# A change to a kernel

A Trainium2 kernel in Tile. Each change is traced through the code before it is run; then its result is given, and at the end why.

## The inputs

The reference program's inputs, by name, type and shape:

~~~text
L0_attn_x: float32 [2, 4096, 256]
L0_attn_sin: float32 [1024, 16]
L0_attn_cos: float32 [1024, 16]
L0_attn_decay: float32 [16, 2, 1]
L0_attn_Wq: float32 [256, 256]
L0_attn_Wv: float32 [256, 256]
L0_attn_Wo: float32 [256, 256]
L0_attn_Wg: float32 [256, 256]
L0_attn_ln_g: float32 [256]
L0_attn_ln_b: float32 [256]
L0_ffn_gate_W: float32 [256, 8]
L0_ffn_W1: float32 [8, 256, 512]
L0_ffn_b1: float32 [8, 512]
L0_ffn_W2: float32 [8, 512, 256]
L0_ffn_b2: float32 [8, 256]
~~~

## The kernel

This version passes the check below.

~~~python
from contextlib import ExitStack
import concourse.bass as bass
import concourse.tile as tile
from concourse import mybir
from concourse.bass import ds, ts
from concourse.masks import make_identity
from concourse._compat import with_exitstack
FP = mybir.dt.float32
I32 = mybir.dt.int32
AF = mybir.ActivationFunctionType
ALU = mybir.AluOpType
AX = mybir.AxisListType
P = 128
TB = 512
NT = TB // P
SL = 256
EPS = 1e-5
FEW = 5
LAG = 1
ENG = mybir.EngineType
IN_ORDER = {ENG.PE, ENG.DVE, ENG.Activation, ENG.SP}
SYNC = mybir.DependencyInfo(mybir.DependencyClass.Sync, mybir.DependencyReason.DATA)
GROUPS = (13, 3)
@with_exitstack
def kernel_body(
    ctx: ExitStack,
    tc: tile.TileContext,
    x: bass.AP,
    decay: bass.AP,
    wqT: bass.AP,
    wvT: bass.AP,
    wgT: bass.AP,
    woT: bass.AP,
    ln_g: bass.AP,
    ln_b: bass.AP,
    gate_w: bass.AP,
    w1: bass.AP,
    b1: bass.AP,
    w2: bass.AP,
    b2: bass.AP,
    out: bass.AP,
):
    nc = tc.nc
    B, L, D = x.shape
    H = decay.shape[0]
    E, _, F = w1.shape
    NC = D // P
    NF = F // P
    NB = B * L // TB
    BPS = L // TB
    DH = D // H
    assert sum(GROUPS) == NB
    xb = x.rearrange("b (n t p) d -> (b n) p t d", t=NT, p=P)
    ob = out.rearrange("b (n t p) d -> (b n) p t d", t=NT, p=P)
    const = ctx.enter_context(tc.tile_pool(name="const", bufs=1))
    ctx.enter_context(tc.manual_schedule(engines=IN_ORDER))
    work = ctx.enter_context(tc.tile_pool(name="work", bufs=2))
    small = ctx.enter_context(tc.tile_pool(name="small", bufs=2))
    slot = ctx.enter_context(tc.tile_pool(name="slot", bufs=2))
    ROW = D + 8
    KEPT = NC * F + D + NF + 1
    dram = ctx.enter_context(tc.tile_pool(name="dram", bufs=1, space=bass.MemoryType.DRAM))
    ps_a = ctx.enter_context(tc.tile_pool(name="ps_a", bufs=3, space=bass.MemoryType.PSUM))
    ps_y = ctx.enter_context(tc.tile_pool(name="ps_y", bufs=2, space=bass.MemoryType.PSUM))
    ps_s = ctx.enter_context(tc.tile_pool(name="ps_s", bufs=3, space=bass.MemoryType.PSUM))
    lam_col = const.tile([P, NC], FP, tag="lam_col", name="lam_col")
    x_tiles = {}
    def load_x(i):
        t = work.tile([P, NT, D], FP, tag="x", name=f"x_{i}", bufs=3)
        nc.sync.dma_start(out=t, in_=xb[i])
        x_tiles[i] = t
    def load_square(name, w):
        t = const.tile([P, NC, D], FP, tag=name, name=name)
        nc.scalar.dma_start(out=t, in_=w.rearrange("(c p) o -> p c o", p=P))
        return t
    load_x(0)
    lam_row = const.tile([1, H], FP, tag="lam_row", name="lam_row")
    nc.scalar.dma_start(out=lam_row, in_=decay[:, 1, :].rearrange("h x -> x h"))
    wv_sb = load_square("wv_sb", wvT)
    wg_sb = load_square("wg_sb", wgT)
    wq_sb = load_square("wq_sb", wqT)
    lng_sb = const.tile([P, NC], FP, tag="lng", name="lng_sb")
    nc.scalar.dma_start(out=lng_sb, in_=ln_g)
    lnb_sb = const.tile([P, NC], FP, tag="lnb", name="lnb_sb")
    nc.scalar.dma_start(out=lnb_sb, in_=ln_b)
    wo_sb = load_square("wo_sb", woT)
    gw_sb = const.tile([P, NC, E], FP, tag="gw", name="gw_sb")
    nc.scalar.dma_start(out=gw_sb, in_=gate_w.rearrange("(c p) e -> p c e", p=P))
    ident = const.tile([P, P], FP, tag="ident", name="ident")
    make_identity(nc, ident)
    ones = const.tile([P, P], FP, tag="ones", name="ones")
    nc.vector.memset(ones, 1.0)
    tri = const.tile([P, P], FP, tag="tri", name="tri")
    nc.gpsimd.affine_select(
        out=tri, in_=ones, compare_op=ALU.is_gt, fill=0.0, base=0,
        pattern=[[1, P]], channel_multiplier=-1,
    )
    half_neg = const.tile([P, NT, 1], FP, tag="half_neg", name="half_neg")
    nc.vector.memset(half_neg, -0.5)
    rank_sb = const.tile([P, NT, E], FP, tag="rank", name="rank_sb")
    for e in range(E):
        nc.vector.memset(rank_sb[:, :, e : e + 1], float(E - e))
    load_x(1)
    load_x(2)
    kept = const.tile([P, E, KEPT], FP, tag="kept", name="kept")
    w2_sb = const.tile([P, E, NF, D], FP, tag="w2_sb", name="w2_sb")
    for e in range(E):
        nc.vector.memset(kept[:, e, KEPT - 1 :], float(E - e))
    def keep(e, after):
        dma = nc.sync.dma_start(
            out=w2_sb[:, e, :, :], in_=w2[e].rearrange("(c p) d -> p c d", p=P)
        )
        if after is not None:
            tc.add_manual_dep(dma.ins, after, SYNC, reason="not all at once")
        at = 0
        for src, n in (
            (w1[e].rearrange("(c p) f -> p c f", p=P), NC),
            (b2[e : e + 1].partition_broadcast(P), 1),
            (b1[:, ts(e, NF)].unsqueeze(1), 1),
        ):
            size = n * src.shape[-1]
            nc.sync.dma_start(
                out=kept[:, e, at : at + size].rearrange("p (c f) -> p c f", c=n), in_=src
            )
            at += size
    nc.vector.tensor_scalar_mul(lng_sb, lng_sb, 0.5)
    nc.vector.tensor_scalar_mul(lnb_sb, lnb_sb, 0.5)
    MAXS = 21
    m_tab = const.tile([1, MAXS, E], FP, tag="m_tab", name="m_tab")
    nc.gpsimd.iota(m_tab, [[1, MAXS], [0, E]], base=0, channel_multiplier=0,
                   allow_small_or_imprecise_dtypes=True)
    e_tab = const.tile([1, MAXS, E], FP, tag="e_tab", name="e_tab")
    nc.gpsimd.iota(e_tab, [[0, MAXS], [1, E]], base=0, channel_multiplier=0,
                   allow_small_or_imprecise_dtypes=True)
    m_rows = const.tile([1, 4, E], FP, tag="m_rows", name="m_rows")
    nc.vector.tensor_scalar_mul(m_rows, m_tab[:, :4, :], float(SL))
    NONE = 2 * TB * max(GROUPS)
    zeros = const.tile([P, 1, D], FP, tag="zeros", name="zeros")
    nc.gpsimd.memset(zeros, 0.0)
    none = const.tile([P, 2 * E - 1, ROW - D], FP, tag="none", name="none")
    nc.gpsimd.iota(none, [[P, 2 * E - 1], [0, ROW - D]], base=NONE, channel_multiplier=1,
                   allow_small_or_imprecise_dtypes=True)
    nc.gpsimd.memset(none[:, :, 1:2], 0.0)
    def put_none(rows, k, n):
        rows = rows.rearrange("(n p) d -> p n d", p=P)
        return (
            nc.gpsimd.dma_start(out=rows[:, :, :D], in_=zeros.broadcast_to([P, n, D])),
            nc.gpsimd.dma_start(out=rows[:, :, D:], in_=none[:, k : k + n, :]),
        )
    no_rows = dram.tile([E * P, ROW], FP, tag="no_rows", name="no_rows")
    put_none(no_rows, 0, E)
    number = const.tile([P, NT, ROW - D], FP, tag="number", name="number")
    nc.gpsimd.iota(number, [[2 * P, NT], [0, ROW - D]], base=0, channel_multiplier=2,
                   allow_small_or_imprecise_dtypes=True)
    class Group:
        def __init__(self, k, n_blocks):
            self.k, self.n_blocks = k, n_blocks
            self.full = max(0, 4 * n_blocks - 7)
            self.rest = 8 * n_blocks + 7 - 2 * self.full
            assert self.rest <= MAXS
            self.cap = n_blocks * TB + P
            self.dump = E * self.cap
            rows = self.dump + (E - 1) * P
            self.xs = dram.tile([rows, ROW], FP, tag=f"xs_{k}", name=f"xs_{k}")
            self.ys = dram.tile(
                [NONE + (2 * E - 1) * P, D], FP, tag=f"ys_{k}", name=f"ys_{k}"
            )
            self.first = const.tile([P, E], FP, tag=f"first_{k}", name=f"first_{k}")
            nc.gpsimd.iota(self.first, [[self.cap, E]], base=0, channel_multiplier=0,
                           allow_small_or_imprecise_dtypes=True)
            self.base = self.first
            self.taken = const.tile([1, E], FP, tag=f"taken_{k}", name=f"taken_{k}")
            nc.vector.memset(self.taken, 0.0)
            self.filled = []
            self.stored = []
            self.dumps = const.tile([1, MAXS, 1], FP, tag=f"dumps_{k}", name=f"dumps_{k}")
            nc.vector.tensor_scalar(
                self.dumps, m_tab[:, :, 0:1], float(E - 1 - self.rest), 0.0, ALU.add, ALU.max
            )
            nc.vector.tensor_scalar(
                self.dumps, self.dumps, float(P), float(self.dump), ALU.mult, ALU.add
            )
            self.off = const.tile([1, MAXS, E], FP, tag=f"off_{k}", name=f"off_{k}")
            nc.vector.scalar_tensor_tensor(
                self.off, m_tab, float(P), self.dumps.broadcast_to([1, MAXS, E]),
                ALU.mult, ALU.subtract,
            )
        def put(self, dma):
            key = f"xs_{self.k}"
            tc.declare_no_dep(dma.ins, group=key, reason="rows of their own")
            tc.add_to_no_dep_group(key, dma.ins)
            self.filled.append(dma.ins.name)
        def put_none(self, row, e):
            self.put(nc.gpsimd.dma_start(out=self.xs[ds(row, P), :], in_=no_rows[ts(e, P), :]))
        def get(self, dma, writers):
            tc.add_to_no_dep_group(f"xs_{self.k}", dma.ins)
            for name in writers:
                tc.add_manual_dep(dma.ins, name, SYNC, reason="rows written before")
        def store(self, dma):
            key = f"ys_{self.k}"
            tc.declare_no_dep(dma.ins, group=key, reason="rows of their own")
            tc.add_to_no_dep_group(key, dma.ins)
            self.stored.append(dma.ins.name)
    groups = [Group(k, n) for k, n in enumerate(GROUPS)]
    for gr in groups:
        for dma in put_none(gr.xs[gr.dump :, :], E, E - 1):
            gr.put(dma)
    place = {}
    for gr in groups:
        for j in range(gr.n_blocks):
            place[len(place)] = (gr, j)
    def rstd_of(var, name):
        n = var.shape[1]
        r = small.tile([P, n, 1], FP, tag="rstd", name=f"rstd_{name}", bufs=4)
        nc.vector.tensor_scalar_add(r, var, EPS)
        nc.gpsimd.tensor_tensor(r, r, half_neg[:, :n, :], ALU.pow)
        return r
    def row_stats(src, name):
        mv = small.tile([P, NT, 2], FP, tag="mv", name=f"mv_{name}")
        for t in range(NT):
            st = small.tile([P, 6], FP, tag="bnst", name=f"bnst_{name}_{t}", bufs=4)
            nc.vector.bn_stats(st, src(t))
            nc.vector.bn_aggr(mv[:, t, :], st)
        return mv
    def normalise(dst, src, mv, r, name):
        less = small.tile([P, 2, 1], FP, tag="less2", name=f"less_{name}")
        nc.vector.scalar_tensor_tensor(
            less, mv[:, 2:, 0:1], -1.0, r[:, 2:, :], ALU.mult, ALU.mult
        )
        for t in range(2):
            nc.vector.tensor_scalar(
                dst[:, t, :], src(t), mv[:, t, 0:1], r[:, t, :], ALU.subtract, ALU.mult
            )
        for t in range(2, NT):
            nc.scalar.activation(
                dst[:, t, :], src(t), AF.Identity, bias=less[:, t - 2, :], scale=r[:, t, :]
            )
    def columns_of(src, dst, name):
        for c in range(NC):
            pt = ps_a.tile([P, TB], FP, tag="pa", name=f"pt_{name}_{c}")
            for t in range(NT):
                nc.tensor.transpose(pt[:, ts(t, P)], src[:, t, ts(c, P)], ident)
            nc.scalar.copy(dst[:, c, :], pt)
    def project(w, xT, o, name):
        ps = ps_a.tile([P, TB], FP, tag="pa", name=name)
        for c in range(NC):
            last = nc.tensor.matmul(
                ps, w[:, c, ts(o, P)], xT[:, c, :], start=(c == 0), stop=(c == NC - 1)
            )
        projected[0] = last.ins.name
        return ps
    projected = [None]
    states = {}
    x1s = {}
    slots = []
    def attention(i):
        x_t = x_tiles.pop(i)
        xT = work.tile([P, NC, TB], FP, tag="xT", name=f"xT_{i}")
        columns_of(x_t, xT, f"x_{i}")
        yield
        state = work.tile([P, NC, TB], FP, tag="state", name=f"state_{i}")
        for o in range(NC):
            v_ps = project(wv_sb, xT, o, f"v_{i}_{o}")
            first = i % BPS == 0
            nc.vector.tensor_tensor_scan(
                state[:, o, :],
                lam_col[:, o : o + 1].broadcast_to([P, TB]),
                v_ps,
                0.0 if first else states[i - 1][:, o, TB - 1 : TB],
                ALU.mult,
                ALU.add,
            )
        states[i] = state
        yield
        gate = work.tile([P, NC, TB], FP, tag="gate", name=f"gate_{i}")
        for o in range(NC):
            g_ps = project(wg_sb, xT, o, f"g_{i}_{o}")
            nc.scalar.activation(gate[:, o, :], g_ps, AF.Tanh, scale=0.5)
            nc.vector.scalar_tensor_tensor(
                gate[:, o, :], gate[:, o, :], 1.0, g_ps, ALU.add, ALU.mult
            )
        yield
        y = work.tile([P, NC, TB], FP, tag="y", name=f"y_{i}", bufs=1)
        for o in range(NC):
            q_ps = project(wq_sb, xT, o, f"q_{i}_{o}")
            nc.vector.tensor_tensor(y[:, o, :], q_ps, state[:, o, :], ALU.mult)
        yield
        yn = work.tile([P, NT, D], FP, tag="y", name=f"yn_{i}", bufs=1)
        yt = []
        for t2 in range(NT // 2):
            pt = ps_y.tile([P, 2, D], FP, tag="py", name=f"yt_{i}_{t2}")
            for u in range(2):
                for c in range(NC):
                    nc.tensor.transpose(
                        pt[:, u, ts(c, P)], y[:, c, ts(2 * t2 + u, P)], ident
                    )
            yt.append(pt)
        mv = row_stats(lambda t: yt[t // 2][:, t % 2, :], f"y{i}")
        r = rstd_of(mv[:, :, 1:2], f"y{i}")
        yield
        normalise(yn, lambda t: yt[t // 2][:, t % 2, :], mv, r, f"y{i}")
        yield
        yg = work.tile([P, NC, TB], FP, tag="yg", name=f"yg_{i}", bufs=1)
        for c in range(NC):
            pt = ps_a.tile([P, TB], FP, tag="pa", name=f"yc_{i}_{c}")
            for t in range(NT):
                nc.tensor.transpose(pt[:, ts(t, P)], yn[:, t, ts(c, P)], ident)
            nc.scalar.activation(
                yg[:, c, :], pt, AF.Identity,
                bias=lnb_sb[:, c : c + 1], scale=lng_sb[:, c : c + 1],
            )
            nc.vector.tensor_tensor(yg[:, c, :], yg[:, c, :], gate[:, c, :], ALU.mult)
        yield
        rr = work.tile([P, NT, ROW], FP, tag="x1", name=f"x1_{i}", bufs=3)
        nc.vector.tensor_scalar_add(rr[:, :, D:], number, float(2 * TB * place[i][1]))
        for t2 in range(NT // 2):
            o_ps = ps_a.tile([P, 2, D], FP, tag="pa", name=f"ao_{i}_{t2}")
            for u in range(2):
                for c in range(NC):
                    nc.tensor.matmul(
                        o_ps[:, u, :], yg[:, c, ts(2 * t2 + u, P)], wo_sb[:, c, :],
                        start=(c == 0), stop=(c == NC - 1),
                    )
            nc.vector.tensor_tensor(
                rr[:, 2 * t2 : 2 * t2 + 2, :D], o_ps, x_t[:, 2 * t2 : 2 * t2 + 2, :], ALU.add
            )
        x1 = rr
        mv = row_stats(lambda t: rr[:, t, :D], f"a{i}")
        r = rstd_of(mv[:, :, 1:2], f"a{i}")
        yield
        normalise(x1[:, :, :D], lambda t: rr[:, t, :D], mv, r, f"a{i}")
        x1s[i] = x1
        yield
        x1T = work.tile([P, NC, TB], FP, tag="x1T", name=f"x1T_{i}", bufs=1)
        columns_of(x1, x1T, f"x1_{i}")
        yield
        lg_ps = ps_a.tile([P, NT, E], FP, tag="pa", name=f"lg_{i}")
        for t in range(NT):
            for c in range(NC):
                nc.tensor.matmul(
                    lg_ps[:, t, :], x1T[:, c, ts(t, P)], gw_sb[:, c, :],
                    start=(c == 0), stop=(c == NC - 1),
                )
        def stat(name):
            return small.tile([P, NT, 1], FP, tag=name, name=f"{name}_{i}")
        def row(name):
            return small.tile([P, NT, E], FP, tag=name, name=f"{name}_{i}")
        def wide(s):
            return s.broadcast_to([P, NT, E])
        m = stat("m")
        nc.vector.tensor_reduce(m, lg_ps, AX.X, ALU.max)
        g = row("g")
        nc.vector.tensor_tensor(g, lg_ps, wide(m), ALU.subtract)
        nc.scalar.activation(g, g, AF.Exp)
        den = stat("den")
        nc.vector.tensor_reduce(den, g, AX.X, ALU.add)
        nc.vector.reciprocal(den, den)
        nc.vector.tensor_tensor(g, g, wide(den), ALU.mult)
        def largest(src, name, hot):
            top = stat(f"top{name}")
            nc.vector.tensor_reduce(top, src, AX.X, ALU.max)
            eq = row(f"eq{name}")
            nc.vector.tensor_tensor(eq, src, wide(top), ALU.is_equal)
            nc.vector.tensor_tensor(eq, eq, rank_sb, ALU.mult)
            best = stat(f"best{name}")
            nc.vector.tensor_reduce(best, eq, AX.X, ALU.max)
            nc.vector.tensor_tensor(hot, eq, wide(best), ALU.is_equal)
            return top, best
        hot = small.tile([P, 2, NT, E], FP, tag="hot", name=f"hot_{i}")
        top1, first = largest(g, "1", hot[:, 0])
        nc.vector.tensor_copy(x1[:, :, D + 1 : D + 2], first)
        rest = row("rest")
        nc.vector.scalar_tensor_tensor(rest, hot[:, 0], -2.0, g, ALU.mult, ALU.add)
        top2, _ = largest(rest, "2", hot[:, 1])
        tot = stat("tot")
        nc.vector.tensor_tensor(tot, top1, top2, ALU.add)
        nc.vector.tensor_scalar_add(tot, tot, 1e-8)
        nc.vector.reciprocal(tot, tot)
        second = x1[:, :, D + 3 : D + 4]
        nc.vector.tensor_tensor(second, top2, tot, ALU.mult)
        nc.vector.tensor_tensor(top1, top1, tot, ALU.mult)
        nc.vector.tensor_tensor(x1[:, :, D + 2 : D + 3], top1, second, ALU.subtract)
        gr, j = place[i]
        taken = row("took")
        nc.vector.tensor_tensor(taken, hot[:, 0], hot[:, 1], ALU.add)
        upto = small.tile([P, NT + 1, E], FP, tag="upto", name=f"upto_{i}")
        nc.vector.memset(upto[:, 0, :], 0.0)
        for t in range(NT):
            nc.vector.tensor_tensor(upto[:, t + 1, :], upto[:, t, :], taken[:, t, :], ALU.add)
        yield
        n_ps = ps_a.tile([P, NT + 1, E], FP, tag="pa", name=f"n_{i}")
        nc.tensor.matmul(n_ps, ones, upto, start=True, stop=False)
        nc.tensor.matmul(n_ps[:, :NT, :], tri, taken, start=False, stop=True)
        at = row("at")
        nc.vector.tensor_tensor(
            at, n_ps[:, :NT, :], gr.base.unsqueeze(1).broadcast_to([P, NT, E]), ALU.add
        )
        base = small.tile([P, E], FP, tag=f"base", name=f"base_{i}")
        nc.vector.tensor_tensor(base, n_ps[:, NT, :], gr.base, ALU.add)
        gr.base = base
        nc.vector.tensor_tensor(
            hot, hot, at.unsqueeze(1).broadcast_to([P, 2, NT, E]), ALU.mult
        )
        pos = small.tile([P, 2, NT, 1], I32, tag="pos", name=f"pos_{i}", bufs=3)
        with nc.allow_low_precision(reason="row numbers are whole and below 2 ** 24"):
            for k in range(2):
                nc.vector.tensor_reduce(pos[:, k], hot[:, k], AX.X, ALU.add)
        for t in range(NT):
            for k in range(2):
                gr.put(nc.gpsimd.indirect_dma_start(
                    out=gr.xs,
                    out_offset=bass.IndirectOffsetOnAxis(ap=pos[:, k, t, :], axis=0),
                    in_=x1s[i][:, t, :],
                    in_offset=None,
                ))
        schedule(gr, j)
        yield
    def schedule(gr, j):
        n = max(0, 4 * (j + 1) - 7) - max(0, 4 * j - 7)
        plan_slots(gr, f"{gr.k}_{j}", n, False)
        if j == gr.n_blocks - 1:
            ends = small.tile([1, E], I32, tag="s_ends", name=f"ends_{gr.k}")
            nc.vector.tensor_copy(ends, gr.base[:1, :])
            for e in range(E):
                row = nc.values_load(
                    ends[:, e : e + 1], engines=[ENG.Pool],
                    min_val=e * gr.cap, max_val=(e + 1) * gr.cap - P,
                )
                gr.put_none(row, e)
            plan_slots(gr, f"{gr.k}_rest", gr.rest, True)
    def plan_slots(gr, name, n, rest):
        if n == 0:
            return
        size = P if rest else SL
        def vec(tag, dtype=FP):
            return small.tile([1, E], dtype, tag=f"s_{tag}", name=f"{tag}_{name}")
        def tab(tag):
            return small.tile([1, MAXS, E], FP, tag=f"s_{tag}", name=f"{tag}_{name}")[:, :n, :]
        def wide(v):
            return v.unsqueeze(1).broadcast_to([1, n, E])
        rows = vec("rows", I32)
        nc.vector.scalar_tensor_tensor(
            rows, gr.base[:1, :], float(size - 1 if rest else 0), gr.first[:1, :],
            ALU.add, ALU.subtract,
        )
        full = vec("full", I32)
        nc.vector.tensor_single_scalar(
            full, rows, size.bit_length() - 1, ALU.logical_shift_right
        )
        if rest:
            nc.vector.tensor_scalar_mul(gr.taken, gr.taken, float(SL // P))
        free = vec("free")
        nc.vector.tensor_tensor(free, full, gr.taken, ALU.subtract)
        upto = vec("upto")
        nc.vector.tensor_tensor_scan(upto, ones[:1, :E], free, 0.0, ALU.mult, ALU.add)
        below = vec("below")
        nc.vector.tensor_tensor(below, upto, free, ALU.subtract)
        got = tab("got")
        nc.vector.tensor_tensor(got, wide(below), m_tab[:, :n, :], ALU.is_le)
        past = tab("past")
        nc.vector.tensor_tensor(past, wide(upto), m_tab[:, :n, :], ALU.is_le)
        nc.vector.tensor_tensor(got, got, past, ALU.subtract)
        row = vec("row")
        nc.vector.tensor_tensor(row, gr.taken, below, ALU.subtract)
        nc.vector.scalar_tensor_tensor(
            row, row, float(size), gr.first[:1, :], ALU.mult, ALU.add
        )
        if not rest:
            took = vec("take")
            nc.vector.tensor_reduce(took, got.rearrange("x m e -> x e m"), AX.X, ALU.add)
            nc.vector.tensor_tensor(gr.taken, gr.taken, took, ALU.add)
        off = gr.off if rest else m_rows
        nc.vector.tensor_tensor(past, wide(row), off[:, :n, :], ALU.add)
        nc.vector.tensor_tensor(past, past, got, ALU.mult)
        at = small.tile([1, MAXS, 1], FP, tag="s_at", name=f"at_{name}")[:, :n, :]
        nc.vector.tensor_reduce(at, past, AX.X, ALU.add)
        plan = small.tile([1, 2, MAXS, 1], I32, tag="s_plan", name=f"plan_{name}", bufs=5)
        if rest:
            nc.vector.tensor_tensor(plan[:, 0, :n, :], at, gr.dumps[:, :n, :], ALU.add)
        else:
            nc.vector.tensor_copy(plan[:, 0, :n, :], at)
        nc.vector.tensor_tensor(got, got, e_tab[:, :n, :], ALU.mult)
        with nc.allow_low_precision(reason="expert numbers"):
            nc.vector.tensor_reduce(plan[:, 1, :n, :], got, AX.X, ALU.add)
        for m in range(n):
            slots.append((gr, f"{name}_{m}", plan, m, size, gr.filled))
        gr.filled = []
    def load_slot(s):
        gr, name, plan, m, size, writers = s
        row = nc.values_load(
            plan[0:1, 0, m, :], engines=[ENG.SP],
            min_val=0, max_val=gr.dump + (E - 1) * P - size,
        )
        xg = slot.tile([P, SL // P, ROW], FP, tag="xg", name=f"xg_{name}", bufs=4)
        xg = xg[:, : size // P, :]
        gr.get(
            nc.sync.dma_start(
                out=xg, in_=gr.xs[ds(row, size), :].rearrange("(p t) d -> p t d", p=P),
            ),
            writers,
        )
        return gr, name, plan, m, size, xg
    def slot_columns(s):
        gr, name, plan, m, size, xg = s
        xgT = slot.tile([P, NC, SL], FP, tag="xgT", name=f"xgT_{name}")[:, :, :size]
        pt = ps_s.tile([P, NC, SL], FP, tag="ps", name=f"xt_{name}")[:, :, :size]
        for c in range(NC):
            for t in range(size // P):
                nc.tensor.transpose(pt[:, c, ts(t, P)], xg[:, t, ts(c, P)], ident)
        nc.vector.tensor_copy(xgT, pt)
        e = nc.values_load(
            plan[0:1, 1, m, :], engines=[ENG.Activation], min_val=0, max_val=E - 1
        )
        w1_t = slot.tile([P, 1, NC * F], FP, tag="w1", name=f"w1_{name}")
        nc.scalar.copy(w1_t, kept[:, ds(e, 1), : NC * F])
        wb = slot.tile([P, 1, KEPT - NC * F], FP, tag="wb", name=f"wb_{name}", bufs=3)
        nc.scalar.copy(wb, kept[:, ds(e, 1), NC * F :])
        w1_t = w1_t[:, 0, :].rearrange("p (c f) -> p c f", c=NC)
        return gr, name, plan, m, size, xg, xgT, w1_t, wb[:, 0, :]
    def slot_first(s):
        gr, name, plan, m, size, xg, xgT, w1_t, wb = s
        b1_t = wb[:, D : D + NF]
        hT = slot.tile([P, NF, SL], FP, tag="hT", name=f"hT_{name}")[:, :, :size]
        per = TB // size
        for f0 in range(0, NF, per):
            ph = ps_s.tile([P, per, size], FP, tag="ps", name=f"ph_{name}_{f0}")
            for u in range(per):
                for c in range(NC):
                    nc.tensor.matmul(
                        ph[:, u, :], w1_t[:, c, ts(f0 + u, P)], xgT[:, c, :],
                        start=(c == 0), stop=(c == NC - 1),
                    )
            for u in range(per):
                f = f0 + u
                nc.scalar.activation(
                    hT[:, f, :], ph[:, u, :], AF.Relu, bias=b1_t[:, f : f + 1]
                )
        return gr, name, plan, m, size, xg, hT, wb
    def slot_second(s):
        gr, name, plan, m, size, xg, hT, wb = s
        n_t = size // P
        b2_t = wb[:, :D].unsqueeze(1)
        e = nc.values_load(plan[0:1, 1, m, :], engines=[ENG.PE], min_val=0, max_val=E - 1)
        y = slot.tile([P, SL // P, D], FP, tag="ysl", name=f"ysl_{name}", bufs=4)[:, :n_t, :]
        po = ps_s.tile([P, SL // P, D], FP, tag="ps", name=f"po_{name}")[:, :n_t, :]
        for t in range(n_t):
            for f in range(NF):
                nc.tensor.matmul(
                    po[:, t, :], hT[:, f, ts(t, P)], w2_sb[:, ds(e, 1), f, :],
                    start=(f == 0), stop=(f == NF - 1),
                )
        first = slot.tile([P, SL // P, 1], FP, tag="first", name=f"first_{name}")[:, :n_t, :]
        nc.vector.tensor_tensor(
            first, xg[:, :, D + 1 : D + 2],
            wb[:, D + NF :].unsqueeze(1).broadcast_to([P, n_t, 1]), ALU.is_equal,
        )
        to = slot.tile([P, SL // P, 1], I32, tag="to", name=f"to_{name}", bufs=4)[:, :n_t, :]
        nc.vector.tensor_tensor(to, first, xg[:, :, D : D + 1], ALU.add)
        nc.vector.tensor_tensor(first, first, xg[:, :, D + 2 : D + 3], ALU.mult)
        nc.vector.tensor_tensor(first, first, xg[:, :, D + 3 : D + 4], ALU.add)
        nc.vector.tensor_tensor(y, po, b2_t.broadcast_to([P, n_t, D]), ALU.add)
        for t in range(n_t):
            nc.vector.scalar_tensor_tensor(
                y[:, t, :], y[:, t, :], first[:, t, :], xg[:, t, :D], ALU.mult, ALU.add
            )
        return gr, size, to, y
    def store_slot(s):
        gr, size, to, y = s
        for t in range(size // P):
            gr.store(nc.gpsimd.indirect_dma_start(
                out=gr.ys,
                out_offset=bass.IndirectOffsetOnAxis(ap=to[:, t, :], axis=0),
                in_=y[:, t, :],
                in_offset=None,
            ))
        left[gr.k] -= size // P
        if left[gr.k] == 0:
            to_load.extend((i, h) for i in place if place[i][0] is gr for h in range(HT))
    HT = NT // 2
    def load_sum(i, h):
        gr, j = place[i]
        y2 = work.tile([P, HT, 2, D], FP, tag="y2", name=f"y2_{i}_{h}", bufs=3)
        dma = nc.sync.dma_start(
            out=y2,
            in_=gr.ys[ts(2 * j + h, TB), :].rearrange("(t p k) d -> p t k d", t=HT, p=P),
        )
        for name in gr.stored:
            tc.add_manual_dep(dma.ins, name, SYNC, reason="rows stored before")
        to_weigh.extend((i, h, t, y2) for t in range(HT))
    def weigh(i, h, t, y2):
        if t == 0:
            stats[i, h] = small.tile([P, HT, 2], FP, tag="mvf", name=f"mvf_{i}_{h}")
        z = y2[:, t, 0, :]
        nc.vector.tensor_tensor(z, z, y2[:, t, 1, :], ALU.add)
        st = small.tile([P, 6], FP, tag="bnst", name=f"bnst_f{i}_{h}_{t}", bufs=4)
        nc.vector.bn_stats(st, z)
        nc.vector.bn_aggr(stats[i, h][:, t, :], st)
        if t == HT - 1:
            to_scale.append((i, h, y2))
    def scale_of(i, h, y2):
        r = rstd_of(stats[i, h][:, :, 1:2], f"f{i}_{h}")
        to_end.append((i, h, y2, r))
    def end(i, h, y2, r):
        less = small.tile([P, HT, 1], FP, tag="less", name=f"less_{i}_{h}")
        nc.vector.scalar_tensor_tensor(
            less, stats[i, h][:, :, 0:1], -1.0, r, ALU.mult, ALU.mult
        )
        for t in range(HT):
            z = y2[:, t, 0, :]
            nc.scalar.activation(z, z, AF.Identity, bias=less[:, t, :], scale=r[:, t, :])
        nc.scalar.dma_start(out=ob[i][:, ts(h, HT), :], in_=y2[:, :, 0, :])
    loaded, turned, hidden, out_of = [], [], [], []
    to_load, to_weigh, to_scale, to_end = [], [], [], []
    stats = {}
    left = {gr.k: 2 * gr.full + gr.rest for gr in groups}
    turn = [0]
    debt = [0.0]
    def load_ahead():
        while slots and len(loaded) + len(turned) < 3:
            loaded.append(load_slot(slots.pop(0)))
    def turn_ahead():
        if loaded and not turned:
            turned.append(slot_columns(loaded.pop(0)))
    def combining():
        return to_load or to_weigh or to_scale or to_end
    def some_combining(n):
        for _ in range(n):
            if to_end:
                end(*to_end.pop(0))
            if to_scale:
                scale_of(*to_scale.pop(0))
            if to_load and len(to_weigh) <= HT:
                load_sum(*to_load.pop(0))
            elif to_weigh:
                weigh(*to_weigh.pop(0))
    def half():
        turn[0] ^= 1
        done, size = 0, P
        if turn[0] or not hidden:
            load_ahead()
            turn_ahead()
            if turned:
                size = done = turned[0][4]
                hidden.append(slot_first(turned.pop(0)))
        if not done and (len(hidden) == 2 or (hidden and not turned and not slots)):
            size = done = hidden[0][4]
            out_of.append(slot_second(hidden.pop(0)))
        elif out_of:
            store_slot(out_of.pop(0))
        load_ahead()
        turn_ahead()
        todo = 3 * len(to_load) + len(to_weigh)
        debt[0] += todo * size / (P * max(1, 2 * sum(left.values()) - 8))
        some_combining(int(debt[0]))
        debt[0] -= int(debt[0])
        return done
    steps = {i: attention(i) for i in range(NB)}
    next(steps[0])
    lam_ch = const.tile([1, H, DH], FP, tag="lam_ch", name="lam_ch")
    nc.vector.tensor_copy(lam_ch, lam_row.unsqueeze(2).broadcast_to([1, H, DH]))
    lam_flat = lam_ch.rearrange("x h d -> x (h d)")
    lam_ps = ps_a.tile([P, TB], FP, tag="pa", name="lam_ps")
    for c in range(NC):
        nc.tensor.transpose(lam_ps[:, c : c + 1], lam_flat[:, ts(c, P)], ident[:1, :1])
    nc.vector.tensor_copy(lam_col, lam_ps[:, :NC])
    to_keep = list(range(E))
    for i in range(NB + 2):
        now = sum(s[4] for s in slots + loaded) + sum(s[4] for s in turned)
        now = 2 * min(5 * SL, now - SL * LAG * (i > FEW))
        def fill(n):
            nonlocal now
            if to_keep:
                keep(to_keep.pop(0), projected[0])
            load_ahead()
            for _ in range(n):
                done = 0
                while now > 0 and done < SL:
                    size = half() or SL
                    done += size
                    now -= size
        older, old, new, after = (
            steps[j] if 0 <= j < NB else iter(()) for j in (i - 2, i - 1, i, i + 1)
        )
        next(old, None)
        next(new, None)
        next(older, None)
        next(old, None)
        fill(1 if i > FEW else 0)
        next(new, None)
        next(old, None)
        next(older, None)
        fill(1)
        next(new, None)
        fill(1)
        next(old, None)
        if 0 < i < NB - 2:
            load_x(i + 2)
        next(after, None)
        fill(1)
        next(old, None)
        fill(1)
        next(older, None)
        fill(10)
    while half() or out_of:
        pass
    while combining():
        some_combining(1)
def kernel(**inputs):
    import numpy as _np
    import concourse.bacc as _bacc
    import concourse.tile as _tile
    from concourse import mybir as _mybir
    from concourse.bass_utils import run_bass_kernel_spmd as _run
    a = {name[3:]: _np.asarray(v) for name, v in inputs.items()}
    def columns(v):
        return v.reshape(-1, P).T
    laid = {
        "x": a["attn_x"],
        "decay": a["attn_decay"],
        "wqT": a["attn_Wq"].T,
        "wvT": a["attn_Wv"].T,
        "wgT": a["attn_Wg"].T,
        "woT": a["attn_Wo"].T,
        "ln_g": columns(a["attn_ln_g"]),
        "ln_b": columns(a["attn_ln_b"]),
        "gate_w": a["ffn_gate_W"],
        "w1": a["ffn_W1"],
        "b1": columns(a["ffn_b1"]),
        "w2": a["ffn_W2"],
        "b2": a["ffn_b2"],
    }
    nc = _bacc.Bacc("TRN2", target_bir_lowering=False, num_devices=1)
    arrays, args = {}, []
    for name, v in laid.items():
        v = _np.ascontiguousarray(v)
        arrays[f"in_{name}_dram"] = v
        args.append(nc.dram_tensor(f"in_{name}_dram", v.shape, _mybir.dt.from_np(v.dtype), kind="ExternalInput").ap())
    args.append(nc.dram_tensor("out_0_dram", laid["x"].shape, _mybir.dt.float32, kind="ExternalOutput").ap())
    with _tile.TileContext(nc) as tc:
        kernel_body(tc, *args)
    r = _run(nc, [arrays], core_ids=[0])
    return r.results[0]["out_0_dram"]
~~~

## The check

Each version is built for the chip and then run in the instruction-level simulator with its race detector on. The run must end, and the outputs must be finite and agree with the reference within bounds. A version can fail by a data race, a semaphore race, a deadlock, NaN or inf, wrong values, a read of memory that it has not written, or a refusal by the build. The simulator fills memory that was never written with NaN and refuses most reads of bytes that still belong to an earlier tile. Tile gives a tile its slot at its first write; tiles of one tag take their slots in the order in which the code first writes them, while other ready work may be reordered; a deadlock over slots is found when the kernel is built.

## Change 1, to the kernel above

~~~diff
--- before.py
+++ after.py
@@ -255,7 +255,7 @@
     slots = []
     def attention(i):
         x_t = x_tiles.pop(i)
-        xT = work.tile([P, NC, TB], FP, tag="xT", name=f"xT_{i}")
+        xT = work.tile([P, NC, TB], FP, tag="xT", name=f"xT_{i}", bufs=1)
         columns_of(x_t, xT, f"x_{i}")
         yield
         state = work.tile([P, NC, TB], FP, tag="state", name=f"state_{i}")
@@ -549,19 +549,21 @@
                     po[:, t, :], hT[:, f, ts(t, P)], w2_sb[:, ds(e, 1), f, :],
                     start=(f == 0), stop=(f == NF - 1),
                 )
-        first = slot.tile([P, SL // P, 1], FP, tag="first", name=f"first_{name}")[:, :n_t, :]
-        nc.vector.tensor_tensor(
-            first, xg[:, :, D + 1 : D + 2],
-            wb[:, D + NF :].unsqueeze(1).broadcast_to([P, n_t, 1]), ALU.is_equal,
-        )
+        weight = slot.tile([P, SL // P, 1], FP, tag="weight", name=f"weight_{name}")[:, :n_t, :]
         to = slot.tile([P, SL // P, 1], I32, tag="to", name=f"to_{name}", bufs=4)[:, :n_t, :]
-        nc.vector.tensor_tensor(to, first, xg[:, :, D : D + 1], ALU.add)
-        nc.vector.tensor_tensor(first, first, xg[:, :, D + 2 : D + 3], ALU.mult)
-        nc.vector.tensor_tensor(first, first, xg[:, :, D + 3 : D + 4], ALU.add)
+        mine = wb[:, D + NF :]
+        nc.vector.scalar_tensor_tensor(
+            to, xg[:, :, D + 1 : D + 2], mine, xg[:, :, D : D + 1], ALU.is_equal, ALU.add
+        )
+        nc.vector.scalar_tensor_tensor(
+            weight, xg[:, :, D + 1 : D + 2], mine, xg[:, :, D + 2 : D + 3],
+            ALU.is_equal, ALU.mult,
+        )
+        nc.vector.tensor_tensor(weight, weight, xg[:, :, D + 3 : D + 4], ALU.add)
         nc.vector.tensor_tensor(y, po, b2_t.broadcast_to([P, n_t, D]), ALU.add)
         for t in range(n_t):
             nc.vector.scalar_tensor_tensor(
-                y[:, t, :], y[:, t, :], first[:, t, :], xg[:, t, :D], ALU.mult, ALU.add
+                y[:, t, :], y[:, t, :], weight[:, t, :], xg[:, t, :D], ALU.mult, ALU.add
             )
         return gr, size, to, y
     def store_slot(s):
@@ -577,9 +579,12 @@
         if left[gr.k] == 0:
             to_load.extend((i, h) for i in place if place[i][0] is gr for h in range(HT))
     HT = NT // 2
+    HELD = 4
+    held = [0]
     def load_sum(i, h):
         gr, j = place[i]
-        y2 = work.tile([P, HT, 2, D], FP, tag="y2", name=f"y2_{i}_{h}", bufs=3)
+        y2 = work.tile([P, HT, 2, D], FP, tag="y2", name=f"y2_{i}_{h}", bufs=HELD)
+        held[0] += 1
         dma = nc.sync.dma_start(
             out=y2,
             in_=gr.ys[ts(2 * j + h, TB), :].rearrange("(t p k) d -> p t k d", t=HT, p=P),
@@ -609,6 +614,7 @@
             z = y2[:, t, 0, :]
             nc.scalar.activation(z, z, AF.Identity, bias=less[:, t, :], scale=r[:, t, :])
         nc.scalar.dma_start(out=ob[i][:, ts(h, HT), :], in_=y2[:, :, 0, :])
+        held[0] -= 1
     loaded, turned, hidden, out_of = [], [], [], []
     to_load, to_weigh, to_scale, to_end = [], [], [], []
     stats = {}
@@ -624,15 +630,15 @@
     def combining():
         return to_load or to_weigh or to_scale or to_end
     def some_combining(n):
+        while to_end:
+            end(*to_end.pop(0))
         for _ in range(n):
-            if to_end:
-                end(*to_end.pop(0))
-            if to_scale:
-                scale_of(*to_scale.pop(0))
-            if to_load and len(to_weigh) <= HT:
+            if to_load and len(to_weigh) <= HT and held[0] < HELD:
                 load_sum(*to_load.pop(0))
             elif to_weigh:
                 weigh(*to_weigh.pop(0))
+        while to_scale:
+            scale_of(*to_scale.pop(0))
     def half():
         turn[0] ^= 1
         done, size = 0, P
~~~

### Trace

1. The diff, in order.
 - `xT`: pool tag "xT" in `work` goes from 2 slots to 1.
 - `slot_second`: tag "first" becomes "weight". Three small VectorE ops are rewritten with `scalar_tensor_tensor`, over columns D..D+3 of `xg` and the last column of `wb`.
 - `load_sum`/`end`: tag "y2" goes from 3 slots to `HELD` = 4. The Python counter `held` rises in `load_sum` and falls in `end`.
 - `some_combining`: `end` now drains once before the loop and `scale_of` once after it. Loads are gated by `held[0] < HELD`. Tags reached: "y2", "mvf" and "less" (`small`), "rstd" (4 slots), "bnst" (4 slots).

2. `xT` with one slot. Readers are the v, g and q projections, in the second, third and fourth segments of `attention(i)`. The main loop runs `next(new)` three times and only then `next(after, None)`, which executes `columns_of` for i+1. For i=0, `next(steps[0])` writes xT_0. Trip 0 then runs v, g and q of block 0 before xT_1 is written. Trips 7 and 15 have the same shape, with no `after` on trip 15. Does PE wait on something behind it? The q matmuls precede the transposes of block i+1 on PE. The residual add reads `x_t`, not xT. This closes on the position of `next(after, None)`.

3. Space. D=256 is consistent with the [P, 2, D] fp32 tiles of one 2 KiB bank. xT loses 2·512·4 = 4096 B per partition; y2 gains 2·2·256·4 = 4096 B. "weight" has the size of "first". There is no net growth.

4. The new VectorE operands. `wb` returns as `wb[:, 0, :]`, width D+NF+1, so `mine` is [P, 1], a legal pointer scalar. `xg[:, :, D+1:D+2]`, `xg[:, :, D:D+1]` and the outputs are [P, n_t, 1]. The first op gives (expert == mine) + number, which the old pair gave. The second gives (expert == mine)·column D+2, and the add of column D+3 follows. The column read as expert is written by `nc.vector.tensor_copy(x1[:, :, D + 1 : D + 2], first)`, and `mine` comes from `kept[:, e, KEPT - 1 :]`. `to` stays I32, and `rows` is already an I32 result of the same kind of instruction. All operands are SBUF tiles starting at partition 0, so the different-quadrant hazard for two SBUF inputs in the Trainium skill's VectorE page does not arise. Values are unchanged.

5. y2 with four slots. A y2 tile lives from its load to the store in `end`. `held` is 4 at most, and `end` lowers it only after its last reader has been written in the code. A fifth y2 is therefore first written after the first one's reads in program order. Can the final loop `while combining(): some_combining(1)` stall with held = 4 and nothing to weigh? Each call empties `to_end` first and `to_scale` last, so the next call lowers `held`. It progresses.

6. "rstd" has four slots. At most four sums can enter `to_end` together, but attention tiles share the tag. Whether that suffices depends on how many are batched, so the size of n is needed first.

7. Size of n. `n_blocks` is 13 and 3. `full` is 45 and 5; `rest` is 111−90 = 21 and 31−10 = 21. `left` is therefore 111 and 31. When group 0 finishes, `to_load` gets 26 entries, so todo = 78 and the divisor is 2·31−8 = 54. That gives 1.44 operations per half of size P and 2.9 per half of size SL, so n is 1 to 3. From that point each load or weigh lowers todo by one, so the rate stays about level while the divisor shrinks.

8. The last store. `store_slot` brings `left[1]` to 0 inside `half()` and extends `to_load` by 3·2 = 6 entries. The same call then computes todo ≥ 18 with divisor max(1, 0−8) = 1 and size at least P. `debt` rises by at least 18, so `some_combining` runs with n ≥ 18. Slots are popped first in, first out, and the final slots are group 1's, so this call occurs whatever the data.

9. That call by hand, with `to_weigh` empty and held = 0 after the initial drain. Trip 1: load A. Trip 2: `len(to_weigh)` = 2 ≤ HT, load B. Trips 3 and 4: weigh A0, A1; A goes to `to_scale`. Trip 5: load C, held 3. Trips 6 and 7: weigh B0, B1. Trip 8: load D, held 4. Trip 9: weigh C0. No `scale_of` or `end` has been issued for A or B.

10. How many "mvf" slots exist at trip 9? `stats[i, h] = small.tile([P, HT, 2], FP, tag="mvf", ...)` gives no `bufs`, and `small` has `bufs=2`. A and B hold both. `nc.vector.bn_aggr(stats[i, h][:, t, :], st)` for C0 is C's first write and needs A's slot. A's remaining readers are `tensor_scalar_add(r, var, EPS)` in `scale_of` and the `less` product in `end`. Both are VectorE instructions issued after the loop, behind C0. ENG.DVE is in `IN_ORDER`, so they cannot move ahead. C0 waits for A's release, and A's release waits for instructions behind C0.

11. Would leftovers from group 0 avoid this? A half-weighed tile at entry only holds one "mvf" slot already. For example [A1, B0, B1] gives weigh A1, load C, B0, B1, load D, C0: the sixth trip. Eighteen trips exceed either count. Before the change each trip tried `end` and `scale_of` first, so A was scaled one trip after A1 and ended one trip later, before C0; two slots were enough. `held` bounds tiles at four, which does not protect a two-slot tag.

12. On the question left in step 6: the batch in that call stops at the third sum's "mvf" write, before any `scale_of`, so "rstd" is not reached first.

13. Weighing. The xT slot, the fused ops and the y2 count hold. The batched `some_combining` puts a third "mvf" write ahead of the first tile's last reads on an in-order engine, on a path with fixed counts. The forecast is a slot deadlock, expected to be found when the kernel is built and before any value is computed.

Verdict before the run: it deadlocks (chance of passing: 4 in 100).

### Result

The version deadlocked.

~~~text
DeadlockException: Deadlock detected!
Tile y2_15_0_12165 (needed by I-12166, InstDMACopy from kernel.py::588) is waiting for a slot of tag 'y2' of pool 'work' (bufs=4); all of that tag's slots are held by y2_13_0_12089, y2_13_1_12091, y2_14_0_12102, y2_14_1_12113.
Tile mvf_14_0_12115 (needed by I-12119, InstBNStatsAggregate from kernel.py::602) is waiting for a slot of tag 'mvf' of pool 'small' (bufs=2); all of that tag's slots are held by mvf_13_0_12093, mvf_13_1_12104.
If the tiles on a line above must be live at the same time, raise bufs= for their tag or give some of them another tag.
  line 745, in kernel: with _tile.TileContext(nc) as tc:
~~~

## Trying a fix

Step 10 found this fault. The message's mvf_14_0 is its C, refused both slots of "mvf" by mvf_13_0 and mvf_13_1, its A and B. The waiting y2_15_0 follows: its slot needs `end` of 13_0, behind the stuck aggregate.

~~~diff
--- before.py
+++ after.py
@@ -595,5 +595,7 @@
     def weigh(i, h, t, y2):
         if t == 0:
-            stats[i, h] = small.tile([P, HT, 2], FP, tag="mvf", name=f"mvf_{i}_{h}")
+            stats[i, h] = small.tile(
+                [P, HT, 2], FP, tag="mvf", name=f"mvf_{i}_{h}", bufs=HELD
+            )
         z = y2[:, t, 0, :]
         nc.vector.tensor_tensor(z, z, y2[:, t, 1, :], ALU.add)
~~~

Each "mvf" tile lives inside its y2 tile's span in `held`, so HELD slots cover every batch. At most four "rstd" tiles then await `end` in the last batch, exactly its four slots, with attention finished; earlier batches are smaller and leave room for attention's one pending tile. "less" is written and read inside `end`. Two more slots of 16 bytes per partition, before padding, are a small space risk. A miscounted "rstd" overlap is the main remaining danger. Chance of passing: 90 in 100.

The patched version passed the check.

The run confirms that `bufs=HELD` on "mvf" removes the deadlock and that nothing it hid fails the check; the patched version was not run on a chip. The patch cures the fault for the check and keeps every line of the change. It gives up only the space of two small slots. "rstd" passed with its four slots, which leave a last batch of four sums no spare.

## Why change 1 failed

Tile's rule decides the case: a first write waits for a free slot of its tag, and an engine in `IN_ORDER` keeps code order, so a slot's last readers must not stand behind the write that needs it. Before the change, each trip of the loop tried `end` and `scale_of` ahead of any weighing, so two "mvf" slots were enough.

On a chip. The build stops while the instructions are being ordered, so no program exists and nothing reaches a chip.

The trace in hindsight. Steps 8 to 10 decided it and hold: n of at least 18, the nine trips, and two "mvf" slots whose last readers come after the loop. The numbering in the tile names puts y2_14_1 before mvf_14_0, as trips 8 and 9 do. All four "y2" holders are sums of group 1, so the final call had no half-weighed leftovers, which settles the doubt of step 11. Step 3 inferred D=256 from bank size; the two terms are equal for any D, so nothing hung on it. The "rstd" question of steps 6 and 12 could not be reached in the failing version; the patched version passed with four slots.

To carry over. When a change moves a tile's last readers out of a loop that also makes first writes of the same tag, count the live tiles for every tag in that chain at the largest trip count. A cap matched to one tag ("y2") does not cover another with fewer slots ("mvf").
